# A change to a kernel

A Trainium2 kernel in raw Bass. Each change is traced through the code before it is run; then its result is given, and at the end why.

## The inputs

From the reference program:

~~~python
kernel_name = 'mk_macaron_d1_jaxref_r8_1f7e15'
_drawn_inputs = setup_inputs
def setup_inputs(seed: int=0):
    np.random.seed(seed)
    _w = jnp.asarray
    def _L0_attn_setup():
        import jax, jax.numpy as jnp
        import numpy as np
        from math import log2, floor
        HEADS = 16
        DIM_HEAD = 64
        SCALE = DIM_HEAD ** (-0.5)
        def _get_slopes(heads):
            def pow2_slopes(n):
                start = 2 ** (-2 ** (-(log2(n) - 3)))
                return [start * start ** i for i in range(n)]
            if log2(heads).is_integer():
                return pow2_slopes(heads)
            c = 2 ** floor(log2(heads))
            return pow2_slopes(c) + pow2_slopes(2 * c)[0::2][:heads - c]
        key = jax.random.key(seed)
        k1, k2, k3 = jax.random.split(key, 3)
        b, n, dim = (2, 256, 128)
        inner = HEADS * DIM_HEAD
        x = jax.random.normal(k1, (b, n, dim), dtype=jnp.float32)
        w_qkv = jax.random.normal(k2, (dim, 3 * inner), dtype=jnp.float32) * dim ** (-0.5)
        w_out = jax.random.normal(k3, (inner, dim), dtype=jnp.float32) * inner ** (-0.5)
        b_out = jnp.zeros((dim,), dtype=jnp.float32)
        return {'x': x, 'w_qkv': w_qkv, 'w_out': w_out, 'b_out': b_out}
    _L0_attn_in = _L0_attn_setup()
    def _L0_ffn_setup():
        import jax, jax.numpy as jnp
        import numpy as np
        import math
        BETA = 0.9
        THRESHOLD = 1.0
        NUM_STEPS = 5
        ALPHA = 2.0
        @jax.custom_vjp
        def spike_fn(u):
            return (u > 0).astype(u.dtype)
        def _spike_fwd(u):
            return (spike_fn(u), u)
        def _spike_bwd(u, g):
            s = jnp.pi / 2.0 * ALPHA * u
            return (g * (ALPHA / 2.0) / (1.0 + s * s),)
        spike_fn.defvjp(_spike_fwd, _spike_bwd)
        key = jax.random.key(seed)
        k1, k2, k3 = jax.random.split(key, 3)
        n_embd = 128
        x = jax.random.normal(k1, (4, 256, n_embd), dtype=jnp.float32)
        W_fc = jax.random.normal(k2, (4 * n_embd, n_embd), dtype=jnp.float32) / math.sqrt(n_embd)
        W_proj = jax.random.normal(k3, (n_embd, 4 * n_embd), dtype=jnp.float32) / math.sqrt(4 * n_embd)
        return {'x': x, 'W_fc': W_fc, 'W_proj': W_proj}
    _L0_ffn_in = _L0_ffn_setup()
    _d = {'L0_attn_x': _L0_attn_in['x'], 'L0_attn_w_qkv': _L0_attn_in['w_qkv'], 'L0_attn_w_out': _L0_attn_in['w_out'], 'L0_attn_b_out': _L0_attn_in['b_out'], 'L0_ffn_W_fc': _L0_ffn_in['W_fc'], 'L0_ffn_W_proj': _L0_ffn_in['W_proj']}
    _x0 = _d['L0_attn_x']
    _d['L0_attn_x'] = jax.random.normal(jax.random.fold_in(jax.random.key(seed), 1), (16, 512, 128), dtype=_x0.dtype)
    del _x0
    return _d
def setup_inputs(seed=0):
    import zlib
    import numpy as np
    out = dict(_drawn_inputs(seed))
    spreads = {'L0_attn_b_out': (0.0, 0.1)}
    factors = {}
    for name, (base, spread) in spreads.items():
        noise = np.random.default_rng([zlib.crc32(name.encode()), seed]).standard_normal(out[name].shape)
        drawn = base * np.exp(spread * noise) if base else spread * noise
        out[name] = jnp.asarray(drawn.astype(out[name].dtype))
    for name, factor in factors.items():
        out[name] = (out[name] * factor).astype(out[name].dtype)
    return out
~~~

## The kernel

This version passes the check below. Parts that the changes do not touch are left out, as marked.

~~~python
from contextlib import ExitStack
import concourse.bass as bass
from concourse import mybir
ALU = mybir.AluOpType
ACT = mybir.ActivationFunctionType
F32 = mybir.dt.float32
F32R = mybir.dt.float32r
P = 128
B, N, C = 16, 512, 128
HEADS, DH = 16, 64
F = 4 * C
NT = N // P
FC = F // P
PAIRS = HEADS // 2
INNER = HEADS * DH
SCALE = DH ** -0.5
EPS = 1e-5
BETA, THRESHOLD, STEPS = 0.9, 1.0, 5
SLOPES = [2.0 ** (-0.5 * (h + 1)) for h in range(HEADS)]
MASKED = 3.0e38
TILES = [[(1, 3)], [(1, 2)], [(0, 3)], [(0, 2)], [(1, 1), (0, 1)], [(1, 0), (0, 0)]]
BEATS = len(TILES)
SEG = {hi: n for n, hi in enumerate(x for t in TILES for x in t)}
SEG_TILE = {hi: k for k, t in enumerate(TILES) for hi in t}
WIDTH = [(i + 1) * P for i in range(NT)]
PCOL = [sum(WIDTH[i + 1:]) for i in range(NT)]
PHEAD = sum(WIDTH)
TRUNS = [[(1, 2), (0, 2)], [(1, 1), (1, 3)], [(0, 1), (0, 3)], [(1, 0)], [(0, 0)]]
# ... lines 29 to 38 stand in the diff
    for t, runs in enumerate(TRUNS):
        col = 0
        for hh, jj in runs:
            if (hh, jj) == (h, j):
# ... lines 43 to 67 stand in the diff
        def sb(name, shape, dt=F32):
            return ctx.enter_context(nc.sbuf_tensor(name, shape, dt))
# ... lines 70 to 77 stand in the diff
                return score_bank[2]
            return (turn_bank + side_bank)[i] if kind[:2] == "fc" else score_bank[i]
        ident = sb("ident", [P, P])
        minus_half = sb("minus_half", [P, NT])
        eps = sb("eps", [P, NT])
        alibi = sb("alibi", [P, HEADS, N])
        wq_hi = sb("wq_hi", [P, INNER], F32R)
        wq_lo = sb("wq_lo", [P, INNER], F32R)
        wk_hi = sb("wk_hi", [P, INNER], F32R)
# ... lines 87 to 93 stand in the diff
        bias = sb("bias", [P, C])
        x_in = sb("x_in", [P, 2, NT, C])
        x1b = sb("x1b", [P, 2, NT, C])
        x1 = sb("x1", [P, NT, C])
        x2 = sb("x2", [P, NT, C])
        x3 = sb("x3", [P, NT, C])
        xn = sb("xn", [P, NT, C])
        stats = sb("stats", [P, 3, NT, 6])
        meanvar = sb("meanvar", [P, 3, NT, 2])
        vareps = sb("vareps", [P, 3, NT])
        rstd = sb("rstd", [P, 3, NT])
# ... lines 105 to 117 left out
        vals = sb("vals", [P, 2, NT, 4 * DH])
        negsc = sb("negsc", [P, 3, N])
        negmax = sb("negmax", [P, 2, 8])
        sums = sb("sums", [P, 2, 8])
# ... lines 122 to 132 stand in the diff
        s_keys = [[sem(f"s_keys_{n}{h}") for h in range(2)] for n in ("even", "odd")]
        s_twice = [[sem(f"s_twice_{n}{h}") for h in range(2)] for n in ("even", "odd")]
        s_xin = [sem("s_xin_even"), sem("s_xin_odd")]
        s_const, s_const0, s_dist0, s_wT = (sem(n) for n in ("s_const", "s_const0", "s_dist0", "s_wT"))
# ... lines 137 to 143 stand in the diff
            {w: sem(f"{n}{w}") for w in (1, 3)} for n in ("s_fc", "s_relu", "s_hid", "s_y", "s_ysb", "s_spk"))
        s_stats, s_mv, s_ve, s_rstd, s_xn, s_xT, s_xhi, s_xlo = (
            {w: sem(f"{n}{w}") for w in (1, 2, 3)}
            for n in ("s_stats", "s_mv", "s_ve", "s_rstd", "s_xn", "s_xT", "s_xhi", "s_xlo"))
# ... lines 148 to 153 stand in the diff
                eng.wait_ge(semaphore, value)
        def tile_no(b, p, k):
            return b * (PAIRS * BEATS) + (p * BEATS + k + 1)
        def turn_no(b, p, t):
            return b * (PAIRS * len(TRUNS)) + (p * len(TRUNS) + t + 1)
        def pair_no(b, p):
            return b * PAIRS + (p + 1)
# ... lines 161 to 166 left out
        def pv_no(b, p, n):
            return b * (PAIRS * NT) + (p * NT + n + 1)
# ... lines 169 to 174 left out
        def before(b, p, back):
            return (b, p - back) if p >= back else (b - 1, p - back + PAIRS)
        def exists(b, p):
            return not isinstance(b, int) or (0 <= b < B)
        def freed(kind, i, b, s):
# ... lines 180 to 184 left out
            if kind in ("t1", "t2", "t3"):
                return s_xlo[int(kind[1])], b + 1
            if kind in ("fc1", "fc3"):
# ... lines 188 to 215 stand in the diff
        def side_at(s, k, offsets):
            s, k = (s, k) if k >= 0 else (s - 1, BEATS - 1)
            return [(n, kind, i, off, s) for n, (ss, kk, kind, i, off) in enumerate(SIDE)
                    if (ss, kk) == (s, k) and off in offsets]
        block = ctx.enter_context(nc.Block())
        @block.sync
        def _(sp):
            xt = x.rearrange("b (t p) c -> b p t c", p=P)
            ot = out.rearrange("b (t p) c -> b p t c", p=P)
            def load_x(b, par):
                wait(sp, s_x1, b - 1)
                sp.dma_start(x_in[:, par, :, :], xt[b] if isinstance(b, int) else
                             xt[bass.ds(b, 1)].rearrange("b p t c -> (b p) t c")).then_inc(s_xin[par], 16)
            def store_x(b):
                wait(sp, s_x3, b + 1)
                sp.dma_start(ot[b] if isinstance(b, int) else
                             ot[bass.ds(b, 1)].rearrange("b p t c -> (b p) t c"), x3[:, :, :]).then_inc(s_stored, 16)
            def place(b, p):
# ... lines 234 to 249 left out
                def top_keys():
                    sp.wait_ge(s_keys[par][1], keys_no(b, p, 1))
                    sp.dma_start(keys[low, par, 0, :].bitcast(F32), k_lo[top, :].bitcast(F32)).then_inc(s_keys[par][0], 16)
# ... lines 253 to 262 left out
            def slots(b, par, last):
                if last >= 2:
                    load_x(b + 2, par)
# ... lines 266 to 279 stand in the diff
                for ahead in range(2):
# ... lines 281 to 286 stand in the diff
                sp.dma_start(ot[B - 1][:, tiles, :], x3[:, tiles, :]).then_inc(s_stored, 16)
            sp.wait_ge(s_stored, 16 * (B + 1))
        @block.tensor
        def _(pe):
# ... lines 291 to 296 left out
            def scores(b, p, k, par):
                first, i = TILES[k][0]
                if i == NT - 1 and (b, p) == (0, 0):
                    pe.wait_ge(s_first[first], 2)
# ... lines 301 to 304 left out
                rows = slice(i * P, (i + 1) * P)
                width = max(WIDTH[i], 2 * P)
                for n, (h, _) in enumerate(TILES[k]):
                    dst = score_bank[k % 3][:, score_col(k, n):score_col(k, n) + width]
                    pe.matmul(dst, q_hi[:, p % 2, h, rows], keys[:, p % 2, h, 0:width], start=True, stop=False)
                    mm = pe.matmul(dst, q_lo[:, p % 2, h, rows], keys[:, p % 2, h, 0:width], start=False, stop=True)
                mm.then_inc(s_scores, 1)
            def turn(b, p, t):
                pe.wait_ge(s_norm, tile_no(b, p, TNEEDS[t]))
                n = len(TRUNS) * p + t
                bb, pp = before(b, p, 1)
                prev = turn_no(b, p, t - 2)
                wait(pe, s_turned_out, prev)
                col = 0
                for h, j in TRUNS[t]:
                    for i in range(j, NT):
                        mm = pe.transpose(turn_bank[n % 2][:, col:col + P],
# ... lines 322 to 337 stand in the diff
                mm.then_inc(s_pv, 1)
            def qk_tile(dst, kind, b, p, par):
# ... lines 340 to 345 left out
            def v_tile(dst, q, i, par):
                for n in range(2):
                    rows = slice((2 * i + n) * P, (2 * i + n + 1) * P)
                    cols = slice(q * 4 * DH, (q + 1) * 4 * DH)
                    mm = product3(dst[:, n * 4 * DH:(n + 1) * 4 * DH], xa_hi[:, par, rows], xa_lo[:, par, rows],
                                  wv_hi[:, cols], wv_lo[:, cols])
                mm.then_inc(s_v, 1)
            def norm_turn(dst, w, b):
                pe.wait_ge(s_xn[w], b + 1)
                for t in range(NT):
                    mm = pe.transpose(dst[:, t * P:(t + 1) * P], xn[:, t, :], ident[:, :])
                mm.then_inc(s_xT[w], 1)
            def fc_tile(dst, w, i, b):
                if i == 0:
                    pe.wait_ge(s_xhi[w], b + 1)
                rows = slice(i * P, (i + 1) * P)
                product3(dst, wfc_hi[:, rows], wfc_lo[:, rows], xf_hi[:, :], xf_lo[:, :],
                         (s_xlo[w], b + 1) if i == 0 else None).then_inc(s_fc[w], 1)
            def y_tile(dst, w, half, b):
                for i in range(FC):
                    pe.wait_ge(s_hid[w], b * FC + (i + 1))
                    for t in range(2):
                        rows = slice((2 * half + t) * P, (2 * half + t + 1) * P)
# ... lines 369 to 386 stand in the diff
                dst = (bank or side_bank[n % 2])[:, :]
                b, par = b + off, (par + off) % 2
                if kind in "qk":
                    qk_tile(dst, kind, b, (s + 1) % PAIRS, par)
                elif kind == "v":
                    v_tile(dst, s // 2, i, par)
                elif kind in ("t1", "t2", "t3"):
                    norm_turn(dst, int(kind[1]), b)
                elif kind in ("fc1", "fc3"):
# ... lines 396 to 421 stand in the diff
            def chain(b, names):
                for n, (s, _, kind, i, off) in enumerate(SIDE):
                    if kind in names:
                        side(n, kind, i, 0, b, s, b % 2, None, end_bank(kind, i))
            def head():
                pe.wait_ge(s_const, 2)
                for ready, raw, bank in ((s_wfc, fc_raw, score_bank[0]), (s_wproj, proj_raw, score_bank[1])):
                    pe.wait_ge(ready, 16)
                    for m in range(FC):
                        mm = pe.transpose(bank[:, m * P:(m + 1) * P], raw[:, m * P:(m + 1) * P], ident[:, :])
                    mm.then_inc(s_wT, 1)
# ... lines 433 to 450 left out
                             (s_xlo[2], 1) if m == 0 else None).then_inc(s_dup, 1)
                pe.wait_ge(s_wvlo, 1)
# ... lines 453 to 481 stand in the diff
                chain(b, ("fc3", "y3"))
            run(pe, slot, head, tail)
        @block.vector
        def _(dve):
            def bias_wait(b, p, k):
                dve.wait_ge(s_scores, tile_no(b, p, k))
            def bias_max(b, p, k):
                col = 0
                for n, (h, i) in enumerate(TILES[k]):
                    src = score_bank[k % 3][:, score_col(k, n):score_col(k, n) + WIDTH[i]]
# ... lines 492 to 495 left out
                ins.then_inc(s_biased, 1)
            def recip(b, p, k):
                dve.wait_ge(s_exp, tile_no(b, p, k))
# ... lines 499 to 504 left out
            def aggregate(w, b):
# ... lines 506 to 508 left out
            def normalise(w, src, b):
# ... lines 510 to 522 left out
            spike_ops = 3 * (STEPS - 1) + 1
            def spike_step(w, b, n, half=None):
                cols, made, base = slice(0, N), s_spk[w], (b - 1 if w == 1 else b) * spike_ops
                if half is not None:
                    cols = slice(half * N // 2, (half + 1) * N // 2)
                    made, base = s_spk_half[half], (0 if w == 1 else spike_ops)
                if n < 2:
                    dve.wait_ge(s_ysb[w], b * 2 + (1 if half == 0 else 2))
                else:
                    dve.wait_ge(made, base + (n if n % 3 != 1 else n - 1))
                mem, sign, fires = (ysb, 1.0, ALU.is_gt) if n < 3 else (negmem, -1.0, ALU.is_lt)
                if n == 0:
                    ins = dve.tensor_scalar(spikes[:, cols], mem[:, cols], THRESHOLD, None, fires)
                elif n % 3 == 0:
                    ins = dve.scalar_tensor_tensor(out=spikes[:, cols], in0=mem[:, cols], scalar=sign * THRESHOLD, in1=spikes[:, cols],
                                                   op0=fires, op1=ALU.add)
                elif n % 3 == 1:
                    ins = dve.scalar_tensor_tensor(out=drive[:, cols], in0=mem[:, cols], scalar=sign * BETA, in1=ysb[:, cols],
                                                   op0=ALU.mult, op1=ALU.add)
                else:
                    ins = dve.scalar_tensor_tensor(out=negmem[:, cols], in0=mem[:, cols], scalar=sign * THRESHOLD, in1=drive[:, cols],
                                                   op0=fires, op1=ALU.subtract)
                ins.then_inc(made, 1)
# ... lines 546 to 549 left out
            def block_by_halves(dst, src, w, b, done):
                def finish(half):
                    tiles = slice(half * NT // 2, (half + 1) * NT // 2)
                    dve.wait_ge(s_spk_half[half], spike_ops * (1 if w == 1 else 2))
                    dve.scalar_tensor_tensor(
                        out=dst[:, tiles, :], in0=spikes[:, half * N // 2:(half + 1) * N // 2].rearrange("p (t c) -> p t c", c=C),
                        scalar=0.5 / STEPS, in1=src[:, tiles, :], op0=ALU.mult,
                        op1=ALU.add).then_inc(s_block_half if half == 0 else done, 1)
# ... lines 558 to 568 left out
            def stats2(b, par):
                dve.wait_ge(s_x1, b + 1)
# ... lines 571 to 587 stand in the diff
                    p = (s + 1) % PAIRS
                    dve.wait_ge(s_qhi, qk_no(b, p))
                    dve.tensor_tensor(q_lo[:, p % 2, 0, :], src, q_hi[:, p % 2, 0, :].bitcast(F32), ALU.subtract).then_inc(s_qlo, 1)
                elif kind == "k":
                    p = (s + 1) % PAIRS
                    dve.wait_ge(s_khi, qk_no(b, p))
                    bb, pp = before(b, p, 1)
                    for h in range(2):
                        wait(dve, s_keys[pp % 2][h], keys_no(bb, pp, h))
                    dve.tensor_tensor(k_lo[:, :], src, keys[:, p % 2, 0, :].bitcast(F32), ALU.subtract).then_inc(s_klo, 1)
                elif kind in ("t1", "t2", "t3"):
                    w = int(kind[1])
# ... lines 600 to 608 stand in the diff
                        dve.wait_ge(s_xin[npar], (nb - npar) * 8 + 16)
                        stats_of(1, x_in[:, npar, :, :], nb)
                    if (s, k) == LN1["normalise"]:
                        normalise(1, x_in[:, npar, :, :], nb)
# ... lines 613 to 619 left out
                    if (s, k) == LN2["normalise"]:
                        normalise(2, x1, nb)
                if -1 in offsets:
                    if (s, k) == LN3["stats"]:
# ... lines 624 to 634 stand in the diff
                    for at, w, off in AGGREGATE:
                        if at == (s, k) and off in offsets:
                            dve.wait_ge(s_stats[w], b + off + 1)
                    if exists(b, s):
                        bias_wait(b, s, k)
                    last = (b, s, k - 2) if k >= 2 else (*before(b, s, 1), BEATS + k - 2)
                    if exists(*last[:2]):
                        recip(*last)
                    if exists(b, s):
                        bias_max(b, s, k)
                    for at, w, off in AGGREGATE:
# ... lines 646 to 651 stand in the diff
                return [n for n, x in enumerate(SIDE) if x[2:4] == (kind, i)][0]
            def head():
                dve.wait_ge(s_xin[0], 16)
                stats_of(1, x_in[:, 0, :, :], 0)
                dve.wait_ge(s_stats[1], 1)
                aggregate(1, 0)
                dve.wait_ge(s_wfc_hi, 1)
                dve.tensor_tensor(wfc_lo[:, :], score_bank[0][:, :], wfc_hi[:, :].bitcast(F32), ALU.subtract).then_inc(s_wfc_lo, 1)
# ... lines 660 to 664 left out
                def weights_low(m, hi, lo):
                    dve.wait_ge(s_whi, m + 1)
                    dve.scalar_tensor_tensor(out=lo[:, :], in0=w_raw[:, m * INNER:(m + 1) * INNER], scalar=-SCALE if m == 0 else 1.0,
                                             in1=hi[:, :].bitcast(F32), op0=ALU.mult, op1=ALU.subtract).then_inc(s_wlo, 1)
# ... lines 669 to 675 left out
                dve.wait_ge(s_stats[2], 1)
# ... lines 677 to 681 left out
                for m, (h, kind) in enumerate(FIRST):
                    dve.wait_ge(s_dup_hi, m + 1)
                    bank = first_bank[m]
                    if kind == "q":
                        ins = dve.tensor_tensor(q_lo[:, 0, h, :], bank[:, :], q_hi[:, 0, h, :].bitcast(F32), ALU.subtract)
                    else:
                        ins = dve.tensor_tensor(keys[DH:P, 0, h, :], bank[DH:P, :], keys[DH:P, 0, h, :].bitcast(F32), ALU.subtract)
                    ins.then_inc(s_first[h], 1)
                dve.wait_ge(s_alibi, 1)
            def tail():
# ... lines 692 to 704 stand in the diff
                low_half(number("t3"), "t3", 0, b, 0, b % 2, end_bank("t3", 0))
                for i in range(FC):
                    dve.wait_ge(s_relu[3], b * FC + (i + 1))
                    dve.tensor_tensor(hid[:, i, :], hid[:, i, :], hid[:, i, :], ALU.mult).then_inc(s_hid[3], 1)
                wait(dve, s_stored, b * 16)
                block_by_halves(x3[:, :, :], x2[:, :, :], 3, b, s_x3)
            run(dve, slot, head, tail)
        @block.scalar
# ... lines 713 to 718 stand in the diff
                col = 0
                for h, i in TILES[k]:
# ... lines 721 to 723 left out
                                         accum_out=sums[:, p % 2, seg:seg + 1])
                    col += WIDTH[i]
                ins.then_inc(s_exp, 1)
            def turned_out(b, p, t):
                act.wait_ge(s_turned, turn_no(b, p, t))
# ... lines 729 to 739 stand in the diff
                    p = (s + 1) % PAIRS
                    dst, made, done = (q_hi, s_q, s_qhi) if kind == "q" else (keys, s_k, s_khi)
                    act.wait_ge(made, qk_no(b, p))
                    act.copy(dst[:, p % 2, 0, :], src).then_inc(done, 1)
                elif kind == "v":
                    q = s // 2
                    act.wait_ge(s_v, v_no(b, q, i))
                    wait(act, s_pv, pv_no(b, 2 * q - 3, NT - 1))
                    act.copy(vals[:, q % 2, 2 * i:2 * i + 2, :], src.rearrange("p (t n) -> p t n", t=2)).then_inc(s_vals, 1)
                elif kind in ("t1", "t2", "t3"):
# ... lines 750 to 752 left out
                    if w == 1:
                        wait(act, s_fc[3], (b - 2) * FC)
                    if w == 3:
                        wait(act, s_fc[1], (b + 2) * FC + FC if not isinstance(b, int) else (min(b + 2, B - 1) + 1) * FC)
                    act.copy(hi, src).then_inc(s_xhi[w], 1)
                elif kind in ("fc1", "fc3"):
                    w = int(kind[2])
                    act.wait_ge(s_fc[w], b * FC + (i + 1))
                    if i == 0:
                        if w == 1:
                            wait(act, s_y[3], (b - 2) * 2)
                        else:
                            wait(act, s_y[1], (b + 3 if not isinstance(b, int) else min(b + 3, B)) * 2)
                    act.activation(hid[:, i, :], src, ACT.Relu).then_inc(s_relu[w], 1)
                elif kind in ("y1", "y3"):
                    w = int(kind[1])
                    act.wait_ge(s_y[w], b * 2 + (i + 1))
                    if w == 1:
                        wait(act, s_x3, b - 2)
# ... lines 772 to 779 stand in the diff
                                high_half(n, kind, i, b + off, ss, (par + off) % 2)
                        elif part == "T":
# ... lines 782 to 789 stand in the diff
                for n, (s, _, kind, i, off) in enumerate(SIDE):
                    if kind in names:
                        high_half(n, kind, i, b, s, b % 2, end_bank(kind, i))
            def head():
                act.wait_ge(s_wT, 1)
                act.copy(wfc_hi[:, :], score_bank[0][:, :]).then_inc(s_wfc_hi, 1)
                act.wait_ge(s_wT, 2)
                act.copy(wproj[:, :, :].rearrange("p t c -> p (t c)"), score_bank[1][:, :]).then_inc(s_wproj_out, 1)
# ... lines 798 to 802 left out
                chain(0, ("t1", "fc1", "y1"))
                act.wait_ge(s_wqkv, 16)
                act.mul(wq_hi[:, :], w_raw[:, 0:INNER], -SCALE).then_inc(s_whi, 1)
# ... lines 806 to 811 stand in the diff
                for h in range(HEADS):
# ... lines 813 to 827 left out
                act.wait_ge(s_wvlo, 1)
# ... lines 829 to 838 stand in the diff
        def _(pool):
            def norm(b, p, k):
                pool.wait_ge(s_rsum, tile_no(b, p, k))
# ... lines 842 to 849 left out
            def inverse_std(w, b):
                pool.wait_ge(s_mv[w], b + 1)
                pool.tensor_tensor(vareps[:, w - 1, :], meanvar[:, w - 1, :, 1], eps[:, :], ALU.add).then_inc(s_ve[w], 1)
                pool.wait_ge(s_ve[w], b + 1)
                pool.tensor_tensor(rstd[:, w - 1, :], vareps[:, w - 1, :], minus_half[:, :], ALU.pow).then_inc(s_rstd[w], 1)
            def slot(b, s, par, offsets):
                for k in range(BEATS):
                    for at, w, off in ((LN1["rstd"], 1, 1), (LN3["rstd"], 3, -1), (LN2["rstd"], 2, 1)):
                        if at == (s, k) and off in offsets:
                            inverse_std(w, b + off)
                    last = (b, s, k - 2) if k >= 2 else (*before(b, s, 1), BEATS + k - 2)
                    if exists(*last[:2]):
                        norm(*last)
                    for n, kind, i, off, _ in side_at(s, k - 1, offsets):
                        if kind in ("fc1", "fc3"):
                            square(int(kind[2]), i, b + off)
            def head():
                pool.memset(ident[:, :], 0.0).then_inc(s_const0, 1)
# ... lines 868 to 875 left out
                pool.affine_select(out=dist, in_=dist, compare_op=ALU.is_ge, fill=MASKED, base=N - P,
                                   pattern=[[-1, N]], channel_multiplier=1).then_inc(s_const, 1)
                pool.wait_ge(s_const, 1)
                inverse_std(1, 0)
                inverse_std(2, 0)
# ... lines 881 to 886 stand in the diff
                                   bias[:, :].rearrange("p (t c) -> p t c", t=1).to_broadcast([P, NT, C]), ALU.add).then_inc(s_x1b, 1)
            def tail():
                for k in range(BEATS - 2, BEATS):
# ... lines 890 to 912 left out
~~~

## The check

Each version is built for the chip and then run in the instruction-level simulator with its race detector on. The run must end, and the outputs must be finite and agree with the reference within bounds. A version can fail by a data race, a semaphore race, a deadlock, NaN or inf, wrong values, a read of memory that it has not written, or a refusal by the build. The simulator fills memory that was never written with NaN and refuses most reads of bytes that still belong to an earlier tile.

## Change 1, to the kernel above

~~~diff
--- before.py
+++ after.py
@@ -29,10 +29,10 @@
 TNEEDS = [max(SEG_TILE[h, i] for h, j in runs for i in range(j, NT)) for runs in TRUNS]
 TRING = 8
 TBEAT = [[1, 2, 4, 5, 5]] * PAIRS
-ATTBEAT = [4] * PAIRS
-PVBEAT = [4] * PAIRS
-PEORDER = [["DPT", "TPD", "TDP", "PTD", "TPD", "PTD"]] * PAIRS
-ACTORDER = [["STAE"] * BEATS] * PAIRS
+ACCBEAT = [6] * PAIRS
+OUTEV = (2, 1)
+PEORDER = [["ADT", "TAD", "TDA", "ATD", "TDA", "ATD"]] * PAIRS
+ACTORDER = [["STE"] * BEATS] * PAIRS
 PVORDER = [0, 1, 2, 3]
 PVLAST = [max(PVORDER.index(j) for _, j in runs) for runs in TRUNS]
 def place_of(h, j):
@@ -43,25 +43,28 @@
                 return t, col
             col += (NT - jj) * P
 SIDE = [
-    (0, 1, "k", 0, 0), (0, 1, "q", 0, 0), (0, 4, "v", 0, 0), (0, 4, "t1", 0, 1), (0, 5, "v", 1, 0),
+    (0, 1, "k", 0, 0), (0, 1, "q", 0, 0), (0, 4, "v", 0, 0), (0, 4, "t1", 0, 1), (0, 4, "pv", 0, 0),
+    (0, 5, "v", 1, 0),
     (1, 0, "fc1", 0, 1), (1, 1, "k", 0, 0), (1, 2, "q", 0, 0), (1, 4, "fc1", 1, 1), (1, 4, "fc1", 2, 1),
-    (1, 5, "out", 0, -1),
-    (2, 0, "out", 1, -1), (2, 0, "fc1", 3, 1), (2, 2, "y1", 0, 1), (2, 3, "q", 0, 0), (2, 3, "k", 0, 0),
-    (2, 4, "y1", 1, 1), (2, 4, "out", 2, -1), (2, 5, "v", 0, 0),
-    (3, 0, "q", 0, 0), (3, 1, "out", 3, -1), (3, 2, "k", 0, 0), (3, 4, "v", 1, 0),
-    (4, 0, "k", 0, 0), (4, 0, "q", 0, 0), (4, 3, "t3", 0, -1), (4, 4, "v", 0, 0), (4, 4, "fc3", 0, -1),
+    (1, 4, "pv", 0, 0),
+    (2, 0, "fc1", 3, 1), (2, 2, "y1", 0, 1), (2, 3, "q", 0, 0), (2, 3, "k", 0, 0), (2, 3, "ot", 0, -1),
+    (2, 4, "y1", 1, 1), (2, 4, "pv", 0, 0), (2, 5, "v", 0, 0),
+    (3, 0, "q", 0, 0), (3, 1, "t3", 0, -1), (3, 2, "k", 0, 0), (3, 4, "v", 1, 0), (3, 4, "pv", 0, 0),
+    (4, 0, "k", 0, 0), (4, 0, "q", 0, 0), (4, 4, "v", 0, 0), (4, 4, "fc3", 0, -1), (4, 4, "pv", 0, 0),
     (4, 5, "v", 1, 0),
     (5, 0, "q", 0, 0), (5, 1, "k", 0, 0), (5, 3, "fc3", 1, -1), (5, 4, "fc3", 2, -1), (5, 4, "fc3", 3, -1),
+    (5, 4, "pv", 0, 0),
     (6, 0, "k", 0, 0), (6, 1, "y3", 0, -1), (6, 1, "y3", 1, -1), (6, 1, "q", 0, 0), (6, 3, "t2", 0, 1),
-    (6, 5, "v", 0, 0),
-    (7, 0, "v", 1, 0), (7, 1, "q", 0, 1), (7, 2, "k", 0, 1),
+    (6, 4, "pv", 0, 0), (6, 5, "v", 0, 0),
+    (7, 0, "v", 1, 0), (7, 1, "pv", 0, 0), (7, 1, "q", 0, 1), (7, 2, "k", 0, 1),
 ]
 FIRST = [(1, "q"), (1, "k"), (0, "q"), (0, "k")]
+STORE = 2
 SPIKE1 = [(2, 5), (2, 5), (3, 0), (3, 1), (3, 4), (3, 4), (4, 4), (4, 4), (4, 4), (4, 4), (5, 0), (5, 3), (5, 4), (5, 4)]
 SPIKE3 = [(6, 3), (6, 3), (6, 3), (6, 5), (6, 5), (7, 0), (7, 1), (7, 1), (7, 2), (7, 3), (7, 3), (7, 5), (7, 5), (7, 5)]
 LN1 = dict(stats=(0, 1), aggregate=(0, 2), rstd=(0, 3), normalise=(0, 3))
 LN2 = dict(stats=(5, 4), aggregate=(6, 0), rstd=(6, 1), normalise=(6, 1))
-LN3 = dict(stats=(3, 2), aggregate=(3, 3), rstd=(3, 4), normalise=(3, 4))
+LN3 = dict(stats=(2, 4), aggregate=(2, 5), rstd=(2, 5), normalise=(3, 0))
 def macaron_kernel(nc: bass.Bass, x, w_qkv, w_out, b_out, w_fc, w_proj, out):
     ctx = ExitStack()
     with ctx:
@@ -70,8 +73,7 @@
         def sem(name):
             return ctx.enter_context(nc.semaphore(name))
         banks = [ctx.enter_context(nc.psum_tensor(f"bank{i}", [P, 512], F32)) for i in range(8)]
-        score_bank, turn_bank, pv_bank, side_bank = banks[0:3], banks[3:5], banks[5], banks[6:8]
-        last_out_bank = side_bank + score_bank[0:2]
+        score_bank, turn_bank, out_bank, side_bank = banks[0:3], banks[3:5], banks[5], banks[6:8]
         first_bank = turn_bank + side_bank
         def end_bank(kind, i):
             if kind[0] == "t":
@@ -87,7 +89,8 @@
         wk_lo = sb("wk_lo", [P, INNER], F32R)
         wv_hi = sb("wv_hi", [P, INNER], F32R)
         wv_lo = sb("wv_lo", [P, INNER], F32R)
-        wo = sb("wo", [P, PAIRS, C])
+        wo_hi = sb("wo_hi", [P, PAIRS, C], F32R)
+        wo_lo = sb("wo_lo", [P, PAIRS, C], F32R)
         wfc_hi = sb("wfc_hi", [P, F], F32R)
         wfc_lo = sb("wfc_lo", [P, F], F32R)
         wproj = sb("wproj", [P, FC, C])
@@ -122,11 +125,14 @@
         rsum = sb("rsum", [P, 2, 8])
         prob = sb("prob", [P, 2, 2, PHEAD])
         probT = sb("probT", [P, TRING, N])
-        attT = sb("attT", [P, PAIRS + 2, N])
+        att_hi = sb("att_hi", [P, 2, N], F32R)
+        att_lo = sb("att_lo", [P, 2, N], F32R)
+        outT = sb("outT", [P, N])
         twice_view = queries[:, 1, :, :, :].rearrange("p h l n -> p (h l n)")
         def weights_twice(kind, low, h):
             return (("qk".index(kind) * 2 + low) * 2 + h) * P
         w_raw = prob[:, :, :, :].rearrange("p a h n -> p (a h n)")[:, 0:3 * INNER]
+        wo_raw = prob[:, :, :, :].rearrange("p a h n -> p (a h n)")[:, 3 * INNER:4 * INNER]
         dist = probT[:, 5, :]
         fc_raw, proj_raw = probT[:, 0, :], probT[:, 1, :]
         s_wfc, s_wproj, s_wqkv, s_wo, s_stored = (sem(n) for n in ("s_wfc", "s_wproj", "s_wqkv", "s_wo", "s_stored"))
@@ -137,7 +143,7 @@
         s_wfc_hi, s_wfc_lo, s_wproj_out, s_whi, s_wlo, s_alibi = (
             sem(n) for n in ("s_wfc_hi", "s_wfc_lo", "s_wproj_out", "s_whi", "s_wlo", "s_alibi"))
         s_scores, s_biased, s_exp, s_rsum, s_norm = (sem(n) for n in ("s_scores", "s_biased", "s_exp", "s_rsum", "s_norm"))
-        s_turned, s_turned_out, s_pv, s_att = (sem(n) for n in ("s_turned", "s_turned_out", "s_pv", "s_att"))
+        s_turned, s_turned_out, s_pv, s_att, s_attlo = (sem(n) for n in ("s_turned", "s_turned_out", "s_pv", "s_att", "s_attlo"))
         s_q, s_qhi, s_qlo, s_k, s_khi, s_klo, s_v, s_vals = (
             sem(n) for n in ("s_q", "s_qhi", "s_qlo", "s_k", "s_khi", "s_klo", "s_v", "s_vals"))
         s_fc, s_relu, s_hid, s_y, s_ysb, s_spk = (
@@ -148,6 +154,7 @@
         s_spk_half = [sem("s_spk_first"), sem("s_spk_second")]
         s_block_half = sem("s_block_half")
         s_wvlo, s_wtwice, s_dup, s_dup_hi, s_first = sem("s_wvlo"), sem("s_wtwice"), sem("s_dup"), sem("s_dup_hi"), [sem("s_first0"), sem("s_first1")]
+        s_acc, s_outT, s_wohi, s_wolo = (sem(n) for n in ("s_acc", "s_outT", "s_wohi", "s_wolo"))
         s_out, s_x1, s_x1b, s_x2, s_x3 = (sem(n) for n in ("s_out", "s_x1", "s_x1b", "s_x2", "s_x3"))
         def wait(eng, semaphore, value):
             if not isinstance(value, int) or value > 0:
@@ -188,28 +195,24 @@
                 return s_relu[int(kind[2])], b * FC + (i + 1)
             if kind in ("y1", "y3"):
                 return s_ysb[int(kind[1])], b * 2 + (i + 1)
-            return s_x2, b * NT + (i + 1)
+            if kind == "pv":
+                bb, pp = before(b, s, 2)
+                return s_attlo, pair_no(bb, pp)
+            return s_x2, b + 1
         def last_user(n, b, offsets):
             for m in range(n - 1, -1, -1):
                 s, _, kind, i, off = SIDE[m]
-                if m % 2 == n % 2 and off in offsets:
+                if m % 2 == n % 2 and off in offsets and (kind != "pv" or exists(*before(b, s, 2))):
                     return freed(kind, i, b + off, s)
             m = len(SIDE) - 1 - (len(SIDE) - 1 - n) % 2
             s, _, kind, i, off = SIDE[m]
             assert kind in "qk"
             return freed(kind, i, b - 1 + off, s)
-        def att_at(p, par):
-            return PAIRS + p if p < 2 and par else p
         def run(eng, slot, head, tail):
             head()
-            for s in range(PAIRS):
-                slot(0, s, 0, (0, 1))
-            for b in range(1, B - 1, 2):
-                for ahead in range(2):
-                    for s in range(PAIRS):
-                        slot(b + ahead, s, (1 + ahead) % 2, (-1, 0, 1))
-            for s in range(PAIRS):
-                slot(B - 1, s, (B - 1) % 2, (-1, 0))
+            for b in range(B):
+                for s in range(PAIRS):
+                    slot(b, s, b % 2, tuple(off for off in (-2, -1, 0, 1) if 0 <= b + off < B))
             tail()
         def q_first(p):
             return [kind for s, _, kind, _, _ in SIDE if s == (p - 1) % PAIRS and kind in "qk"] == ["q", "k"]
@@ -266,14 +269,14 @@
                 for s in range(PAIRS):
                     if s < PAIRS - 1 or last >= 1:
                         place(*((b, s + 1) if s < PAIRS - 1 else (b + 1, 0)))
-                if not isinstance(b, int) or b > 0:
-                    store_x(b - 1)
+                    if s == STORE and b > 1:
+                        store_x(b - 2)
             load_x(0, 0)
             sp.dma_start(fc_raw.rearrange("p (t c) -> p t c", c=C), w_fc.rearrange("(t p) c -> p t c", p=P)).then_inc(s_wfc, 16)
             sp.dma_start(proj_raw, w_proj).then_inc(s_wproj, 16)
             sp.dma_start(w_raw, w_qkv).then_inc(s_wqkv, 16)
             sp.dma_start(bias[:, :], b_out.rearrange("(a c) -> a c", a=1).to_broadcast([P, C])).then_inc(s_wo, 16)
-            sp.dma_start(wo[:, :, :], w_out.rearrange("(m p) c -> p m c", p=P)).then_inc(s_wo, 16)
+            sp.dma_start(wo_raw.rearrange("p (m c) -> p m c", c=C), w_out.rearrange("(m p) c -> p m c", p=P)).then_inc(s_wo, 16)
             load_x(1, 1)
             slots(0, 0, 2)
             for b in range(1, B - 3, 2):
@@ -281,6 +284,7 @@
                     slots(b + ahead, (1 + ahead) % 2, 2)
             for b in range(B - 3, B):
                 slots(b, b % 2, min(2, B - 1 - b))
+            store_x(B - 2)
             for half in range(2):
                 tiles = slice(half * NT // 2, (half + 1) * NT // 2)
                 sp.wait_ge(*((s_block_half, 2) if half == 0 else (s_x3, B)))
@@ -322,16 +326,15 @@
                                           prob[:, p % 2, h, PCOL[i] + j * P:PCOL[i] + (j + 1) * P], ident[:, :])
                         col += P
                 mm.then_inc(s_turned, 1)
-            def pv(b, p, j):
+            def pv(bank, b, p, j):
                 tiles = [place_of(h, j) for h in range(2)]
                 pe.wait_ge(s_turned_out, turn_no(b, p, max(t for t, _ in tiles)))
                 if j == PVORDER[0]:
                     pe.wait_ge(s_vals, v_no(b, p // 2, 1))
-                    wait(pe, s_att, pair_no(b, p - 1))
                 for h in range(2):
                     t, col = tiles[h]
                     width = (NT - j) * P
-                    mm = pe.matmul(pv_bank[h * DH:(h + 1) * DH, j * P:N],
+                    mm = pe.matmul(bank[h * DH:(h + 1) * DH, j * P:N],
                                    vals[:, (p // 2) % 2, j, (p % 2) * P + h * DH:(p % 2) * P + (h + 1) * DH],
                                    probT[:, turn_slot(p, t), col:col + width], start=(j == PVORDER[0]),
                                    stop=(j == PVORDER[-1]), skip_group_check=True)
@@ -369,18 +372,20 @@
                         mm = pe.matmul(dst[:, t * C:(t + 1) * C], hid[:, i, rows], wproj[:, i, :],
                                        start=(i == 0 and t == 0), stop=(i == FC - 1), skip_group_check=True)
                 mm.then_inc(s_y[w], 1)
-            def out_tile(dst, t, b, par):
-                pe.wait_ge(s_att, pair_no(b, PAIRS - 1))
-                for m in range(PAIRS):
-                    mm = pe.matmul(dst[:, 0:C], attT[:, att_at(m, par), t * P:(t + 1) * P], wo[:, m, :],
-                                   start=(m == 0), stop=(m == PAIRS - 1))
+            def accumulate(b, p):
+                pe.wait_ge(s_att, pair_no(b, p))
+                if p == 0:
+                    wait(pe, s_outT, b)
+                rows, halves = wo_hi[:, p, :], (att_hi[:, p % 2, :], att_lo[:, p % 2, :])
+                pe.matmul(out_bank[:, :], rows, halves[0], start=(p == 0), stop=False)
+                pe.matmul(out_bank[:, :], wo_lo[:, p, :], halves[0], start=False, stop=False)
+                pe.wait_ge(s_attlo, pair_no(b, p))
+                pe.matmul(out_bank[:, :], rows, halves[1], start=False, stop=(p == PAIRS - 1)).then_inc(s_acc, 1)
+            def out_turn(dst, b):
+                pe.wait_ge(s_outT, b + 1)
+                for t in range(NT):
+                    mm = pe.transpose(dst[:, t * P:(t + 1) * P], outT[:, t * P:(t + 1) * P], ident[:, :])
                 mm.then_inc(s_out, 1)
-            def last_out(t, pairs, par):
-                for m in pairs:
-                    mm = pe.matmul(last_out_bank[t][:, 0:C], attT[:, att_at(m, par), t * P:(t + 1) * P], wo[:, m, :],
-                                   start=(m == 0), stop=(m == PAIRS - 1), skip_group_check=True)
-                if pairs[-1] == PAIRS - 1:
-                    mm.then_inc(s_out, 1)
             def side(n, kind, i, off, b, s, par, last, bank=None):
                 if last:
                     wait(pe, *last)
@@ -396,26 +401,32 @@
                     fc_tile(dst, int(kind[2]), i, b)
                 elif kind in ("y1", "y3"):
                     y_tile(dst, int(kind[1]), i, b)
+                elif kind == "pv":
+                    for j in PVORDER:
+                        pv(bank or side_bank[n % 2], *before(b, s, 2), j)
                 else:
-                    out_tile(dst, i, b, par)
-            def keep_warm(count):
+                    out_turn(dst, b)
+            def keep_warm(count, warm_bank=out_bank):
                 for _ in range(count):
-                    pe.matmul(pv_bank[:, 0:P], ident[:, :], ident[:, :], start=True, stop=True)
+                    pe.matmul(warm_bank[:, 0:P], ident[:, :], ident[:, :], start=True, stop=True)
             def slot(b, s, par, offsets, between=None):
-                t_of, pv_of = before(b, s, 1), before(b, s, 2)
+                t_of = before(b, s, 1)
                 for k in range(BEATS):
                     if exists(b, s):
                         scores(b, s, k, par)
                     for part in PEORDER[s][k]:
-                        if part == "P" and k == PVBEAT[s] and exists(*pv_of):
-                            for j in PVORDER:
-                                pv(*pv_of, j)
+                        if part == "A":
+                            for back in (3, 2):
+                                if ACCBEAT[(s + 2 - back) % PAIRS] == k + BEATS * (back - 2) and exists(*before(b, s, back)):
+                                    accumulate(*before(b, s, back))
                         elif part == "T":
                             for t in range(len(TRUNS)):
                                 if TBEAT[s][t] == k and exists(*t_of):
                                     turn(*t_of, t)
                         elif part == "D":
                             for n, kind, i, off, _ in side_at(s, k, offsets):
+                                if kind == "pv" and not exists(*before(b, s, 2)):
+                                    continue
                                 side(n, kind, i, off, b, s, par, last_user(n, b, offsets))
                     if between:
                         between(k)
@@ -453,29 +464,26 @@
                 pe.wait_ge(s_wo, 32)
                 keep_warm(5)
             def tail():
-                b, par = B - 1, (B - 1) % 2
+                b = B - 1
                 six, seven = (b, PAIRS - 2), (b, PAIRS - 1)
-                for j in PVORDER:
-                    pv(*six, j)
-                turn(*seven, 0)
-                wait(pe, s_biased, tile_no(*seven, BEATS - 1))
                 for n in range(2):
                     wait(pe, *last_user(len(SIDE) - (len(SIDE) - n) % 2, b, (-1, 0)))
-                last_out(0, range(PAIRS - 2), par)
-                turn(*seven, 1)
-                last_out(1, range(PAIRS - 2), par)
-                turn(*seven, 2)
-                turn(*seven, 3)
-                last_out(2, range(PAIRS - 2), par)
-                turn(*seven, 4)
-                last_out(3, range(PAIRS - 2), par)
+                for back in (3,):
+                    if ACCBEAT[PAIRS - 1] >= BEATS:
+                        accumulate(b, PAIRS - 3)
                 for j in PVORDER:
-                    pv(*seven, j)
-                for t in range(NT):
-                    last_out(t, (PAIRS - 2,), par)
-                pe.wait_ge(s_att, pair_no(*seven))
-                for t in range(NT):
-                    last_out(t, (PAIRS - 1,), par)
+                    pv(side_bank[0], *six, j)
+                for t in range(3):
+                    turn(*seven, t)
+                accumulate(*six)
+                for t in range(3, len(TRUNS)):
+                    turn(*seven, t)
+                for j in PVORDER:
+                    pv(side_bank[1], *seven, j)
+                keep_warm(6, score_bank[0])
+                accumulate(*seven)
+                keep_warm(4, score_bank[0])
+                out_turn(turn_bank[0], b)
                 keep_warm(16)
                 chain(b, ("t3",))
                 keep_warm(5)
@@ -571,17 +579,19 @@
                 stats_of(2, x1, b)
                 dve.tensor_tensor(x1b[:, par, :, :], x1[:, :, :],
                                   bias[:, :].rearrange("p (t c) -> p t c", t=1).to_broadcast([P, NT, C]), ALU.add).then_inc(s_x1b, 1)
-            def residual2(src, t, b, par):
-                dve.wait_ge(s_out, b * NT + (t + 1))
-                if t == 0:
-                    dve.wait_ge(s_x1b, b + 1)
-                dve.tensor_tensor(x2[:, t, :], src[:, 0:C], x1b[:, par, t, :], ALU.add).then_inc(s_x2, 1)
+            def residual2(src, b, par):
+                dve.wait_ge(s_out, b + 1)
+                dve.wait_ge(s_x1b, b + 1)
+                dve.tensor_tensor(x2[:, :, :], src.rearrange("p (t c) -> p t c", c=C), x1b[:, par, :, :], ALU.add).then_inc(s_x2, 1)
             def stats3(b):
-                dve.wait_ge(s_x2, b * NT + NT)
+                dve.wait_ge(s_x2, b + 1)
                 stats_of(3, x2, b)
             def finish3(b):
                 wait(dve, s_stored, b * 16)
                 add_spikes(x3[:, :, :], x2[:, :, :], 3, b, s_x3)
+            def attention_low(bank, b, p):
+                dve.wait_ge(s_att, pair_no(b, p))
+                dve.tensor_tensor(att_lo[:, p % 2, :], bank[:, :], att_hi[:, p % 2, :].bitcast(F32), ALU.subtract).then_inc(s_attlo, 1)
             def low_half(n, kind, i, b, s, par, bank=None):
                 src = (bank or side_bank[n % 2])[:, :]
                 if kind == "q":
@@ -600,9 +610,19 @@
                     dve.wait_ge(s_xhi[w], b + 1)
                     hi, lo = (xa_hi[:, par, :], xa_lo[:, par, :]) if w == 2 else (xf_hi[:, :], xf_lo[:, :])
                     dve.tensor_tensor(lo, src, hi.bitcast(F32), ALU.subtract).then_inc(s_xlo[w], 1)
-                elif kind == "out":
-                    residual2(src, i, b, par)
+                elif kind == "ot":
+                    residual2(src, b, par)
+                elif kind == "pv":
+                    attention_low((bank or side_bank[n % 2]), *before(b, s, 2))
+            def third_spikes(b, s, k):
+                for n in range(spike_ops):
+                    if (s, k) == SPIKE3[n]:
+                        spike_step(3, b, n)
+                if (s, k) == SPIKE3[spike_ops]:
+                    finish3(b)
             def steps(b, s, k, par, offsets):
+                if -2 in offsets:
+                    third_spikes(b - 2, s + PAIRS, k)
                 if 1 in offsets:
                     nb, npar = b + 1, 1 - par
                     if (s, k) == LN1["stats"]:
@@ -624,11 +644,7 @@
                         stats3(b - 1)
                     if (s, k) == LN3["normalise"]:
                         normalise(3, x2, b - 1)
-                    for n in range(spike_ops):
-                        if (s, k) == SPIKE3[n]:
-                            spike_step(3, b - 1, n)
-                    if (s, k) == SPIKE3[spike_ops]:
-                        finish3(b - 1)
+                    third_spikes(b - 1, s, k)
             AGGREGATE = [(LN1["aggregate"], 1, 1), (LN3["aggregate"], 3, -1), (LN2["aggregate"], 2, 1)]
             def slot(b, s, par, offsets):
                 for k in range(BEATS):
@@ -646,6 +662,8 @@
                         if at == (s, k) and off in offsets:
                             aggregate(w, b + off)
                     for n, kind, i, off, ss in side_at(s, k - 1, offsets):
+                        if kind == "pv" and not exists(*before(b, ss, 2)):
+                            continue
                         low_half(n, kind, i, b + off, ss, (par + off) % 2)
                     steps(b, s, k, par, offsets)
             def number(kind, i=0):
@@ -692,13 +710,13 @@
                 b = B - 1
                 for k in range(BEATS - 2, BEATS):
                     recip(b, PAIRS - 1, k)
-                for t in range(NT):
-                    residual2(last_out_bank[t], t, b, b % 2)
-                    if t > 0:
-                        dve.wait_ge(s_x2, b * NT + t)
-                        dve.bn_stats(stats[:, 2, t - 1, :], x2[:, t - 1, :])
-                dve.wait_ge(s_x2, b * NT + NT)
-                dve.bn_stats(stats[:, 2, NT - 1, :], x2[:, NT - 1, :]).then_inc(s_stats[3], 1)
+                for s in range(2):
+                    for k in range(BEATS):
+                        third_spikes(b - 1, s + PAIRS, k)
+                attention_low(side_bank[0], b, PAIRS - 2)
+                attention_low(side_bank[1], b, PAIRS - 1)
+                residual2(turn_bank[0][:, :], b, b % 2)
+                stats3(b)
                 dve.wait_ge(s_stats[3], b + 1)
                 aggregate(3, b)
                 normalise(3, x2, b)
@@ -713,6 +731,8 @@
         def _(act):
             def exps(b, p, k):
                 act.wait_ge(s_biased, tile_no(b, p, k))
+                if (b, p, k) == (0, 1, 0):
+                    act.wait_ge(s_wolo, 1)
                 if k == 0:
                     bb, pp = before(b, p, 2)
                     wait(act, s_turned, turn_no(bb, pp, len(TRUNS) - 1))
@@ -729,11 +749,15 @@
                 bb, pp = before(b, p, 2 if t < 3 else 1)
                 wait(act, s_pv, pv_no(bb, pp, PVLAST[t + 2 if t < 3 else t - 3]))
                 act.copy(probT[:, turn_slot(p, t), :], turn_bank[(len(TRUNS) * p + t) % 2][:, :]).then_inc(s_turned_out, 1)
-            def att_out(b, p, par):
+            def att_out(bank, b, p):
                 act.wait_ge(s_pv, pv_no(b, p, NT - 1))
-                if p == 2:
-                    wait(act, s_out, b * NT)
-                act.copy(attT[:, att_at(p, par), :], pv_bank[:, :]).then_inc(s_att, 1)
+                back, q = before(b, p, 2)
+                wait(act, s_acc, pair_no(back, q))
+                act.copy(att_hi[:, p % 2, :], bank[:, :]).then_inc(s_att, 1)
+            def out_copy(b):
+                act.wait_ge(s_acc, pair_no(b, PAIRS - 1))
+                wait(act, s_out, b)
+                act.copy(outT[:, :], out_bank[:, :]).then_inc(s_outT, 1)
             def high_half(n, kind, i, b, s, par, bank=None):
                 src = (bank or side_bank[n % 2])[:, :]
                 if kind in "qk":
@@ -772,8 +796,12 @@
                     else:
                         wait(act, s_x1, b + 3 if not isinstance(b, int) else min(b + 3, B))
                     act.copy(ysb[:, i * 2 * C:(i + 1) * 2 * C], src[:, 0:2 * C]).then_inc(s_ysb[w], 1)
+                elif kind == "pv" and exists(*before(b, s, 2)):
+                    att_out((bank or side_bank[n % 2]), *before(b, s, 2))
             def slot(b, s, par, offsets):
                 for k in range(BEATS):
+                    if (s, k) == OUTEV and b > 0:
+                        out_copy(b - 1)
                     for part in ACTORDER[s][k]:
                         if part == "S":
                             for n, kind, i, off, ss in side_at(s, k - 1, offsets):
@@ -782,8 +810,6 @@
                             for t in range(len(TRUNS)):
                                 if TBEAT[s][t] == k and exists(*before(b, s, 1)):
                                     turned_out(*before(b, s, 1), t)
-                        elif part == "A" and k == ATTBEAT[s] and exists(*before(b, s, 2)):
-                            att_out(*before(b, s, 2), par if s >= 2 else 1 - par)
                         elif part == "E" and exists(b, s):
                             exps(b, s, k)
             def chain(b, names):
@@ -806,6 +832,8 @@
                 act.copy(wk_hi[:, :], w_raw[:, INNER:2 * INNER]).then_inc(s_whi, 1)
                 act.copy(wv_hi[:, :], w_raw[:, 2 * INNER:3 * INNER]).then_inc(s_whi, 1)
                 act.wait_ge(s_const, 3)
+                act.wait_ge(s_wo, 32)
+                act.copy(wo_hi[:, :, :].rearrange("p m c -> p (m c)"), wo_raw).then_inc(s_wohi, 1)
                 act.wait_ge(s_whi, 3)
                 copy_twice("q", 0, wq_hi)
                 copy_twice("k", 0, wk_hi)
@@ -829,10 +857,12 @@
             def tail():
                 b = B - 1
                 turned_out(b, PAIRS - 1, 0)
-                att_out(b, PAIRS - 2, b % 2)
-                for t in range(1, len(TRUNS)):
+                turned_out(b, PAIRS - 1, 1)
+                att_out(side_bank[0], b, PAIRS - 2)
+                for t in range(2, len(TRUNS)):
                     turned_out(b, PAIRS - 1, t)
-                att_out(b, PAIRS - 1, b % 2)
+                att_out(side_bank[1], b, PAIRS - 1)
+                out_copy(b)
                 chain(b, ("t3", "fc3", "y3"))
             run(act, slot, head, tail)
         @block.gpsimd
@@ -881,6 +911,9 @@
                 pool.wait_ge(s_xn[2], 1)
                 pool.wait_ge(s_whi, 3)
                 pool.tensor_tensor(wv_lo[:, :], w_raw[:, 2 * INNER:3 * INNER], wv_hi[:, :].bitcast(F32), ALU.subtract).then_inc(s_wvlo, 1)
+                pool.wait_ge(s_wohi, 1)
+                pool.tensor_tensor(wo_lo[:, :, :].rearrange("p m c -> p (m c)"), wo_raw,
+                                   wo_hi[:, :, :].rearrange("p m c -> p (m c)").bitcast(F32), ALU.subtract).then_inc(s_wolo, 1)
                 pool.wait_ge(s_wo, 32)
                 pool.wait_ge(s_x1, 1)
                 pool.tensor_tensor(x1b[:, 0, :, :], x1[:, :, :],
~~~

### Trace

1. Hunks, in order.
 - Constants: ACCBEAT, OUTEV and STORE are new. PEORDER has "A" for "P", and ACTORDER is "STE".
 - SIDE loses four "out" entries and gains eight "pv" and one "ot"; t3 moves to (3,1) and LN3 moves earlier.
 - banks[5] becomes out_bank, and pv goes to side_bank[n % 2].
 - wo splits into wo_hi and wo_lo. attT becomes att_hi, att_lo (ring of 2) and outT. wo_raw is staged in prob.
 - New semaphores: s_attlo, s_acc, s_outT, s_wohi, s_wolo.
 - freed, last_user and run change, and the store moves to slot 2 of b.
 - PE: accumulate, out_turn, tail. DVE: residual2 in one go, attention_low, third_spikes, tail. ACT: att_out, out_copy, tail. Pool: wo_lo.

2. Space. attT took 10*512*4 = 20480 B and wo 4096 B. The new tensors are wo_hi and wo_lo at 8192 B, att_hi and att_lo at 8192 B, and outT at 2048 B. The total shrinks.

3. Staging. wo_raw is prob columns 3072 to 4095 of 5120, which lies in the half prob[:, 1] (from 2560). Pair 0 writes only the lower half. The first pair 1 exp has `act.wait_ge(s_wolo, 1)`, and s_wolo follows s_wohi, so both readers are done before the overwrite. Both s_wo DMAs are waited for at the full 32. Settled.

4. Store counts. store_x(b - 2) for b = 2..15 stores 0..13, then store_x(14), then two halves: 15*16 + 32 = 272 = 16*(B+1). finish3(b-1) at (7,5) of b waits for (b-1)*16, met by the store at slot 2 of b. third_spikes(b - 2, s + 8, k) matches nothing, since every SPIKE3 entry has s < 8. These counts hold.

5. Accumulation. `ACCBEAT == k + BEATS * (back - 2)` with 6 holds only for back 3, k 0. So slot s beat 0 accumulates pair s-3, whose pv was in slot s-1 (pair 5: pv at (7,1), accumulate at the next slot 0). att_out(p) waits for s_acc of p-2, protecting the ring of 2; attention_low waits for s_att, hence for the same. Pair 7 of b-1 accumulates at (2,0), out_copy(b-1) runs on ACT at (2,1), and pair 0 of b starts at (3,0) behind `wait(pe, s_outT, b)`. The group in out_bank is intact.

6. Numbering SIDE, since bank and last user depend on n:
 - 0 k, 1 q, 2 v, 3 t1, 4 pv, 5 v, 6 fc1, 7 k, 8 q, 9 fc1, 10 fc1, 11 pv
 - 12 fc1 (2,0), 13 y1 (2,2), 14 q (2,3), 15 k (2,3), 16 ot (2,3), 17 y1, 18 pv, 19 v
 - 20 q, 21 t3, 22 k, 23 v, 24 pv, 25 k, 26 q, 27 v, 28 fc3, 29 pv, 30 v
 - 31 q, 32 k, 33 to 35 fc3, 36 pv, 37 k, 38 y3, 39 y3, 40 q, 41 t2, 42 pv, 43 v, 44 v, 45 pv, 46 q, 47 k.
 The length is 48. The wraparound gives m = 46 (q) for n = 0 and 47 (k) for n = 1, so the assert holds.

7. When is a bank freed, relative to PE's own order? In beat k PE does `scores(b, s, k)` and then the parts. DVE in beat k+1 first does `bias_wait(b, s, k)` with its own k (that is, k+1), and only later runs low_half for side_at(s, k). ACT in beat k+1 runs "S" first, with no scores wait of that beat. So three entries in one beat, where the third reuses the first's bank, are safe only if the first is released by ACT.
 - (0,4): pv 4 waits for v 2, s_vals, by ACT. Fine.
 - (1,4): pv 11 waits for fc1 9, s_relu, by ACT. Fine.
 - (4,4): pv 29 waits for v 27. Fine.
 - (5,4): pv 36 waits for fc3 34, s_relu. Fine.
 - (6,1): q 40 waits for y3 38, s_ysb. Fine.
 - (2,3): ot 16 waits for q 14. This needs a closer look.

8. Entry 16 in b = 0: off -1 is not in (0, 1), so it is skipped. In b = 1 the offsets are (-1, 0, 1). last_user(16): m = 15 has the wrong parity; m = 14 matches, and returns freed("q", 0, 1, 2). The q branch of freed is in left-out lines. The printed reader that finishes with that bank is DVE: `dve.wait_ge(s_qhi, ...)`, then the subtract from src with `then_inc(s_qlo, 1)`. Safe release therefore means s_qlo.

9. By hand at b = 1, s = 2, k = 3. PE issues scores(1,2,3), then "ATD": tile 14 into side_bank[0], tile 15 into side_bank[1], then blocks before tile 16 for q 14's low half. ACT at (2,4) "S" copies q and raises s_qhi. DVE finishes beat 3 and enters beat 4: `dve.wait_ge(s_scores, tile_no(1, 2, 4))`. That increment comes from scores(1,2,4), which stands behind tile 16 on PE. DVE never reaches low_half for tile 14. PE waits for s_qlo, and DVE waits for s_scores. Could DVE run that low half earlier? Its only call in slot is after bias_wait, recip and bias_max, and DVE's queue is strict FIFO. The cycle stands. Before the change (2,3) held only q and k, so it did not exist.

10. If the unseen branch returned s_qhi instead, tile 16 would overwrite a bank DVE has still to read, a race. That reading would also leave earlier reuses after a q unprotected, which the passing version makes implausible.

11. LN3: ot's low half is at (2,4) ahead of stats3, aggregate is at (2,5), and Pool's inverse_std in the same beat waits for s_mv, which DVE raises without needing Pool's delayed norm. No second cycle.

12. Tail: last_user gives entry 44 for bank 0 and pv 45 for bank 1, both free before pv(six) and pv(seven). keep_warm on score_bank[0] follows turn 4, whose s_norm implies all biasing is done. out_turn into turn_bank[0] follows turned_out of turn 3. Orderly, though not reached.

13. Ranking: the cycle at b = 1, slot 2, beat 3 is certain on every schedule, because both queues are in order. The race in step 10 depends on an unlikely hidden line. The forecast is that the kernel stops with PE and DVE waiting on each other.

Verdict before the run: it deadlocks (chance of passing: 5 in 100).

### Result

The version deadlocked.

~~~text
DeadlockException: Deadlock detected!
simulate(): machine quiescent with 17 timeline(s) still parked — deadlock:
  core 0 I-15517: parked on SemWait { wait: SyncWait { sync_type: semaphore, id: 125, ant_name: Some("s_scores"), wait_mode: sem_ge_imm, wait_value: Some(65), wait_reg: None }, receive_overhead_ns: 11 }
  core 0 I-174: parked on SemWait { wait: SyncWait { sync_type: semaphore, id: 137, ant_name: Some("s_qlo"), wait_mode: sem_ge_imm, wait_value: Some(11), wait_reg: None }, receive_overhead_ns: 0 }
  core 0 I-21747: parked on SemWait { wait: SyncWait { sync_type: semaphore, id: 130, ant_name: Some("s_turned"), wait_mode: sem_ge_imm, wait_value: Some(48), wait_reg: None }, receive_overhead_ns: 4 }
  core 0 I-2590: parked on SemWait { wait: SyncWait { sync_type: semaphore, id: 137, ant_name: Some("s_qlo"), wait_mode: sem_ge_imm, wait_value: Some(11), wait_reg: None }, receive_overhead_ns: 12 }
  core 0 I-27265: parked on SemWait { wait: SyncWait { sync_type: semaphore, id: 128, ant_name: Some("s_rsum"), wait_mode: sem_ge_imm, wait_value: Some(63), wait_reg: None }, receive_overhead_ns: 35 }
[cut]
~~~

## Trying a fix

Step 9 found this: `s_scores` 65 is tile_no(1, 2, 4), and `s_qlo` 11 likely tile 14's release; the message is cut. A repair must issue "ot" in a beat after ACT frees its bank: (2, 2) follows `OUTEV` and keeps `LN3`.

~~~diff
--- before.py
+++ after.py
@@ -48,5 +48,5 @@
     (1, 0, "fc1", 0, 1), (1, 1, "k", 0, 0), (1, 2, "q", 0, 0), (1, 4, "fc1", 1, 1), (1, 4, "fc1", 2, 1),
     (1, 4, "pv", 0, 0),
-    (2, 0, "fc1", 3, 1), (2, 2, "y1", 0, 1), (2, 3, "q", 0, 0), (2, 3, "k", 0, 0), (2, 3, "ot", 0, -1),
+    (2, 0, "fc1", 3, 1), (2, 2, "y1", 0, 1), (2, 2, "ot", 0, -1), (2, 3, "q", 0, 0), (2, 3, "k", 0, 0),
     (2, 4, "y1", 1, 1), (2, 4, "pv", 0, 0), (2, 5, "v", 0, 0),
     (3, 0, "q", 0, 0), (3, 1, "t3", 0, -1), (3, 2, "k", 0, 0), (3, 4, "v", 1, 0), (3, 4, "pv", 0, 0),
~~~

Entry 14 becomes ot, behind fc1 12, which ACT frees. Entries 15 q and 16 k wait for y1 13 (ACT) and ot (DVE at beat 3, whose scores PE has already issued). Entries from 17 on keep their banks. `s_outT` comes from ACT at (2,1), and x2 is ready before stats3. The remaining risk is a hidden race or count in the later slots or the tail, which the deadlock kept from running; a pass is likelier. Chance of passing: 82 in 100.

The patched version passed the check.

The pass bears out the cycle, and step 12's tail has now run to the end; the patched version was not run on a chip. The patch cures the fault and keeps all of the change, giving up one beat of slack between `out_copy` and "ot". "A repair must issue "ot" in a beat after ACT frees its bank" is too narrow: a bank whose last entry PE issued in an earlier beat serves too where the vector queue releases it, as the bank of entry 16 does here, and moving "q" out of the beat would break this cycle as well (not run). The try's list of last users also does not hold in every block. In block 15, where no entry of offset 1 runs, "ot" comes behind q 8, which the vector queue releases at (1, 3), and q 15 comes behind pv 11; in block 0, where "ot" is absent, k 16 comes behind fc1 12. No other beat needs mending.

## Why change 1 failed

The deciding rule is that two in-order queues stop when each waits for what the other holds behind its own wait. It comes from the code plus the Trainium skill's TensorE page: VectorE is strict FIFO and matmuls keep program order, only LDWEIGHTS being pulled ahead. A chip would therefore hang too (not run). Before the change one beat alone held three entries, (6, 1), and there the scalar queue releases the first.

The trace in hindsight. Step 9 decided it, and the run bore it out. Recounted and right: the 48 entries of step 6, 272 in step 4, and 18432 B of new tensors against 24576 B removed in step 2. Step 8 rested on the left-out "q" branch of `freed`, and step 10 on plausibility; the printed wait on `s_qlo` settles both. The value 11 also fits tile 14, pair 3 of b = 1, if `qk_no`, whose body is left out, is b * 8 + p, as the head's first pair going to `s_first` suggests. Step 7's release of "v" by `s_vals` remains a left-out line. The tail in step 12 was not reached by the failing version; the patched version ran it and passed.

To carry over. When entries are added to a beat of a two-bank side schedule, number the list again and, wherever a third entry shares a beat, check that the engine which releases the first one's bank reaches that release, in its own order, without waiting for anything that the tensor queue issues behind the third entry's wait.
